# A change to a kernel

A Trainium2 kernel in raw Bass. Each change is traced through the code before it is run; then its result is given, and at the end why.

## The inputs

The reference program's inputs, by name, type and shape:

~~~text
L0_attn_x: float32 [4, 1024, 128]
L0_attn_conv_w: float32 [128, 1, 4]
L0_attn_conv_b: float32 [128]
L0_attn_x_proj_dt_w: float32 [64, 128]
L0_attn_dt_proj_w: float32 [128, 64]
L0_attn_dt_proj_b: float32 [128]
L0_attn_B_proj_w: float32 [16, 128]
L0_attn_C_proj_w: float32 [16, 128]
L0_attn_A_log: float32 [128, 16]
L0_attn_D_param: float32 [128]
L0_ffn_gate_w: float32 [8, 128]
L0_ffn_gate_b: float32 [8]
L0_ffn_w1: float32 [8, 128, 176]
L0_ffn_b1: float32 [8, 176]
L0_ffn_w3: float32 [8, 128, 176]
L0_ffn_b3: float32 [8, 176]
L0_ffn_w2: float32 [8, 176, 128]
L0_ffn_b2: float32 [8, 128]
L0_ffn_sw1: float32 [128, 176]
L0_ffn_sb1: float32 [176]
L0_ffn_sw3: float32 [128, 176]
L0_ffn_sb3: float32 [176]
L0_ffn_sw2: float32 [176, 128]
L0_ffn_sb2: float32 [128]
L0_c: float32 [4, 128]
L0_wmod: float32 [128, 768]
~~~

## The kernel

This version passes the check below. Parts that the changes do not touch are left out, as marked.

~~~python
from contextlib import ExitStack
import concourse.bass as bass
from concourse import mybir
ALU = mybir.AluOpType
ACT = mybir.ActivationFunctionType
AX = mybir.AxisListType
F32 = mybir.dt.float32
BF16 = mybir.dt.bfloat16
U32 = mybir.dt.uint32
F32R = mybir.dt.float32r
HIGH_BITS = 0xFFFFF000
P = 128
CH = 512
SUB = CH // P
NB = 4
L = 1024
NCH = NB * L // CH
NS = 16
TAPS = 4
R = 64
E = 8
H = 176
HR = E * H
HA = HR + H
JR = HR // P
JA = -(-HA // P)
LAST = HA - (JA - 1) * P
EPS = 1e-5
HRING = 4
HP = 3
assert HR % P == 0
def width(j):
    return P if j < JA - 1 else LAST
class Chunk:
    def __init__(self, off, i=None, mult=0):
        self.off, self.i, self.mult = off, i, mult
        self.par = off % 2
    def plus(self, d):
        return Chunk(self.off + d, self.i, self.mult)
    def count(self, per, extra):
        v = self.off * per + extra
        return v if self.i is None else self.i * (self.mult * per) + v
EARLY = 8
SLOT_STATES = {1: 8, 3: 9, 5: 10, 7: 11, 9: 12, 10: 13, 11: 14, 12: 15}
assert EARLY + len(SLOT_STATES) == NS
DECAYS_0, DECAYS_1, DECAYS_2 = 4, 9, 14
AT_HT, AT_CONV, AT_SILU, AT_ENDS, AT_SPLIT, AT_SOFT, AT_MID = 3, 3, 7, 8, 9, 10, 11
ROUTER_STAGES = 14
STEPS = NCH + 2
def ring_order(number):
    scan, experts = number < NCH, number >= 2
    out = [("N", n) for n in range(EARLY)] if scan else []
    for slot in range(1, JA + 1):
        if experts and slot <= JR:
            out.append(("R", slot - 1))
        if scan and slot in SLOT_STATES:
            out.append(("N", SLOT_STATES[slot]))
    return out
def ring_start(number):
    return sum(len(ring_order(n)) for n in range(number))
def adaln_kernel(nc, x, conv_w, conv_b, xdt_w, dt_w, dt_b, b_w, c_w, a_log, d_par, gate_w, gate_b,
# ... lines 62 to 64 left out
    c_dram = nc.dram_tensor("c_scratch", (2, NS, CH), F32).ap()
    with ExitStack() as ctx:
        def sb(name, shape, dt=F32):
            return ctx.enter_context(nc.sbuf_tensor(name, shape, dt))
        def bank(name, dt=F32):
            return ctx.enter_context(nc.psum_tensor(name, [P, CH], dt))
        def sem(name):
            return ctx.enter_context(nc.semaphore(name))
# ... lines 73 to 90 left out
        convw_sb = sb("convw_sb", [P, TAPS])
# ... lines 92 to 113 left out
        x_sb = sb("x_sb", [P, 2, SUB, P])
        stats = sb("stats", [P, 2, SUB, 6])
        mv = sb("mv", [P, 2, SUB, 2])
        ve = sb("ve", [P, 2, SUB])
        half = sb("half", [P, SUB])
        r0 = sb("r0", [P, 2, SUB])
        nt = sb("nt", [P, 2, 2, SUB])
        rstd = sb("rstd", [P, 2, SUB])
        xn = sb("xn", [P, 2, SUB, P])
        h_t = sb("h_t", [P, 2, TAPS - 1 + CH])
        cv = sb("cv", [P, 2, CH])
        e_one, miss = cv[:, 0, :], cv[:, 1, :]
        xc = sb("xc", [P, 2, CH])
        z_abs = sb("z_abs", [P, CH])
        z_pos = sb("z_pos", [P, CH])
# ... lines 129 to 145 left out
        x2, o_sb = mix_work[:, 0:2, :], mix_work[:, 2:4, :]
# ... lines 147 to 178 left out
        misc_t = misc[:, :].rearrange("p (s d) -> p s d", s=SUB)
        names = """w_in wr_in w2_in wm_in vz x_in ones_set id_set idb_set selz sel_s selp sel_e iota_set halo_set
        vecT vec_ready projT proj_ready bcw_ready cond_ready condT condt_ready dtT dtt_ready stepw_ps stepw_ready
        mod_ps mod_ready mod_a mod_b mods_ready aexp_ready aneg_ready b2_a b2_b b2_c b2_ready modp_set modm_set modt_set modg_set
        st1 mv1 ve1 r1 nt1 rstd1 xn1 xnT1 ht_ready halo conv_step conv_ready xc_ready zdt_ready zdt_abs zdt_used
        eneg_ready eone_ready lone_ready lzero_ready miss_ready dt_ready u_ready bcp_ready bhi_ready crow_ready
        brest_ready bmid_ready b_ready c_dram_in decay_ready
        bb_ready ub_done scan_done carry_done cmul acc_step acc_ready
        x_used x2_ready x2_done diag_set mods_b st2 mv2 ve2 r2 nt2 rstd2 xn2 xnT2 h2_ready hh_ready h2s_ready whi_ready wsplit_ready half_set base_ready lg_ready nmax_ready ls_ready
        ge_ready gsum_ready grec_ready score_ready biased_ready top_ready topi_ready topf_ready hot_ready hots_ready
        rw_ready rwh_ready rwr_ready rwm_ready r3_ready rwT_ready rwt_ready
        p3_ready u3_done p1_ready z_done s_done rwb_ready hg_done w2_done v2_ready out_ps out_ready
        st_out"""
        S = {n: sem(n) for n in names.split()}
        (w_in, wr_in, w2_in, wm_in, vz, x_in, ones_set, id_set, idb_set, selz, sel_s, selp, sel_e, iota_set,
         halo_set, vecT, vec_ready, projT, proj_ready, bcw_ready, cond_ready, condT, condt_ready, dtT, dtt_ready,
         stepw_ps, stepw_ready, mod_ps, mod_ready, mod_a, mod_b, mods_ready, aexp_ready, aneg_ready, b2_a, b2_b,
         b2_c, b2_ready, modp_set, modm_set, modt_set, modg_set, st1, mv1, ve1, r1, nt1, rstd1, xn1, xnT1, ht_ready, halo, conv_step,
         conv_ready, xc_ready, zdt_ready, zdt_abs, zdt_used, eneg_ready, eone_ready, lone_ready, lzero_ready, miss_ready,
         dt_ready, u_ready, bcp_ready, bhi_ready, crow_ready, brest_ready, bmid_ready, b_ready,
         c_dram_in, decay_ready, bb_ready, ub_done, scan_done, carry_done, cmul, acc_step, acc_ready,
         x_used, x2_ready, x2_done, diag_set, mods_b, st2, mv2, ve2, r2, nt2, rstd2, xn2, xnT2, h2_ready, hh_ready, h2s_ready, whi_ready, wsplit_ready, half_set, base_ready, lg_ready, nmax_ready,
         ls_ready, ge_ready, gsum_ready, grec_ready, score_ready, biased_ready, top_ready, topi_ready, topf_ready,
         hot_ready, hots_ready, rw_ready, rwh_ready, rwr_ready, rwm_ready, r3_ready, rwT_ready, rwt_ready,
         p3_ready, u3_done, p1_ready, z_done, s_done, rwb_ready, hg_done, w2_done, v2_ready, out_ps,
# ... lines 204 to 206 left out
        def alone(eng):
            eng.nop(nofuse=True)
        def run(eng, step):
            step(0, Chunk(0))
            step(1, Chunk(1))
            with eng.Fori(0, (NCH - 4) // 2) as i:
                step(2, Chunk(2, i, 2))
                step(3, Chunk(3, i, 2))
            for number in range(NCH - 2, STEPS):
                step(number, Chunk(number))
        def stages(number):
            return number < NCH - 1, number < NCH, 1 <= number <= NCH, number >= 2
        @block.sync
        def _(sp):
            def rows(dst, src, s):
                sp.dma_start(dst, src).then_inc(s, 16)
            def one(v):
                return v.rearrange("(a n) -> a n", a=1)
# ... lines 225 to 270 left out
            def step(number, c):
                prep, scan, head, experts = stages(number)
                if prep:
                    load_x(c.plus(1))
                    save_c(c.plus(1))
                    for g in range(4):
                        spread_c(c.plus(1), g)
                if experts:
                    store(c.plus(-2))
            run(sp, step)
        @block.gpsimd
        def _(pool):
# ... lines 283 to 304 left out
            flat = sel_expert[:, :, :].rearrange("r j m -> r (j m)")
            pool.tensor_tensor(flat, sel_part[:, 0, :], sel_part[:, 1, :], ALU.add).then_inc(sel_e, 1)
            pool.wait_ge(sel_e, 1)
            pool.tensor_tensor(flat, flat, sel_part[:, 2, :], ALU.add).then_inc(sel_e, 1)
            pool.memset(half[:, :], -0.5).then_inc(half_set, 1)
            pool.iota(iota_f[:, :], [[1, E]], base=0, channel_multiplier=0,
                      allow_small_or_imprecise_dtypes=True).then_inc(iota_set, 1)
            def state(k, n):
                if n == 1 and (k.i is not None or k.off):
                    pool.wait_ge(acc_step, k.count(NS - 1, 0))
                pool.wait_ge(scan_done, k.count(NS, n + 1))
                if n % 4 == 0:
                    pool.wait_ge(c_in[n // 4], k.count(16, 16))
                h = h_s[:, n % HRING, :]
                if k.par == 0:
                    alone(pool)
                    pool.tensor_copy(carry[:, n:n + 1], h[:, CH - 1:CH]).then_inc(carry_done, 1)
                dst = acc[:, k.par, :] if n == 0 else hc[:, n % 2, :]
                if n >= 3:
                    pool.wait_ge(acc_step, k.count(NS - 1, n - 2))
                pool.tensor_tensor(dst, h, c_all[:, n, :], ALU.mult).then_inc(cmul, 1)
            def add(k, n):
                pool.wait_ge(cmul, k.count(NS, n + 1))
                if n >= 2:
                    pool.wait_ge(acc_step, k.count(NS - 1, n - 1))
                a = acc[:, k.par, :]
                pool.tensor_tensor(a, a, hc[:, n % 2, :], ALU.add).then_inc(acc_step, 1)
            def rsqrt_start(k, which, ve_sem, r_sem):
                pool.wait_ge(ve_sem, k.count(1, 1))
                pool.tensor_tensor(r0[:, which, :], ve[:, which, :], half[:, :], ALU.pow).then_inc(r_sem, 1)
            pool.wait_ge(half_set, 1)
            rsqrt_start(Chunk(0), 0, ve1, r1)
            def step(number, c):
                prep, scan, head, experts = stages(number)
                for n in range(NS):
                    if scan:
                        state(c, n)
                        if n >= 2:
                            add(c, n - 1)
                    if n == 1 and head:
                        rsqrt_start(c.plus(-1), 1, ve2, r2)
                    if n == 3 and prep:
                        rsqrt_start(c.plus(1), 0, ve1, r1)
                if scan:
                    add(c, NS - 1)
            run(pool, step)
        @block.scalar
        def _(act):
# ... lines 353 to 357 left out
            act.dma_start(dt_rows[:, :], dt_w).then_inc(wm_in, 16)
            act.dma_start(convw_sb[:, :], conv_w.rearrange("d a t -> d (a t)")).then_inc(wm_in, 16)
            act.dma_start(alog_sb[:, :], a_log).then_inc(wm_in, 16)
            act.dma_start(gateb_sb[:, :], gate_b.rearrange("(a n) -> a n", a=1).broadcast_to([P, E]))\
# ... lines 362 to 367 left out
            act.activation(a_exp[:, :], alog_sb[:, :], ACT.Exp).then_inc(aexp_ready, 1)
            def load_table(func):
                return act.activation(probe[:, :], some, func)
            def modulate_prep(k):
                act.wait_ge(xnT1, k.count(1, 1))
                act.wait_ge(modp_set, (k.off // 2 + 1) if k.i is None else k.i + k.off // 2 + 1)
                act.activation(h_t[:, k.par, TAPS - 1:], misc[:, :], ACT.Identity, bias=mod_prep[:, 0:1],
                               scale=mod_prep[:, 1:2]).then_inc(ht_ready, 1)
            def conv_silu(k):
                act.wait_ge(conv_ready, k.count(1, 1))
                act.activation(xc[:, k.par, :], cv[:, 1, :], ACT.Silu, bias=vec[:, CONVB:CONVB + 1])\
                   .then_inc(xc_ready, 1)
            def softplus_ends(k):
                bias = vec[:, DTB:DTB + 1]
                act.wait_ge(zdt_ready, k.count(1, 1))
                act.activation(z_abs[:, :], misc[:, :], ACT.Abs, bias=bias).then_inc(zdt_abs, 1)
                act.activation(z_pos[:, :], misc[:, :], ACT.Relu, bias=bias).then_inc(zdt_used, 1)
            def softplus(k):
                act.wait_ge(zdt_abs, k.count(1, 1))
                act.activation(e_neg[:, :], z_abs[:, :], ACT.Exp, scale=-1.0).then_inc(eneg_ready, 1)
                act.wait_ge(eneg_ready, k.count(1, 1))
                act.activation(e_one, e_neg[:, :], ACT.Identity, bias=1.0).then_inc(eone_ready, 1)
                act.wait_ge(eone_ready, k.count(1, 1))
                act.activation(l_one[:, :], e_one, ACT.Ln).then_inc(lone_ready, 1)
            def split_high(k):
                act.wait_ge(bcp_ready, k.count(1, 1))
                act.activation(b_split[:, k.par, :], misc[0:96, :], ACT.Copy).then_inc(bhi_ready, 1)
                act.activation(c_rows[:, :], misc[0:32, :], ACT.Copy).then_inc(crow_ready, 1)
            def split_mid(k):
                act.wait_ge(brest_ready, k.count(1, 1))
                for lo, hi in ((32, 64), (64, 96)):
                    act.activation(b_split[lo:hi, k.par, :], b_rest[lo:hi, :], ACT.Copy).then_inc(bmid_ready, 1)
            def decays(k, first, end):
                if first == 0:
                    act.wait_ge(dt_ready, k.count(1, 1))
                    if k.i is None and k.off == 0:
                        act.wait_ge(mod_ps, 1)
                        act.wait_ge(sel_e, 2)
                for n in range(first, end):
                    if k.i is not None or k.off:
                        act.wait_ge(scan_done, k.count(NS, n + 1 - NS))
                    act.activation(decay[:, n, :], dt_sb[:, :], ACT.Exp, scale=a_neg[:, n:n + 1])\
                       .then_inc(decay_ready, 1)
            def u3_tile(k, j):
                m = width(j)
                act.wait_ge(p3_ready, k.count(JA, j + 1))
                if j >= 2:
                    act.wait_ge(z_done, k.count(JA, j - 1))
                act.activation(u3[0:m, j % 2, :], p3_bank[0:m, :], ACT.Identity, bias=vec[0:m, B3 + j:B3 + j + 1])\
                   .then_inc(u3_done, 1)
# ... lines 418 to 428 left out
            act.wait_ge(aneg_ready, 1)
            some = vec[:, 0:1]
            act.wait_ge(vec_ready, 1)
            modulate_prep(Chunk(0))
            conv_silu(Chunk(0))
            softplus_ends(Chunk(0))
            split_high(Chunk(0))
            split_mid(Chunk(0))
            softplus(Chunk(0))
            def step(number, c):
# ... lines 439 to 443 left out
                    u3_tile(f, 1)
                if head:
                    act.wait_ge(x2_ready, g.count(1, 1))
                    act.wait_ge(st2, g.count(1, 1))
                    act.activation(x2[:, g.par, :], misc[:, :], ACT.Copy).then_inc(x2_done, 1)
                if scan:
                    decays(c, DECAYS_1, DECAYS_2)
                if head:
                    act.wait_ge(modm_set, (g.off // 2 + 1) if g.i is None else g.i + g.off // 2 + 1)
                    act.wait_ge(xnT2, g.count(1, 1))
                    act.activation(h2_t[:, :], misc[:, :], ACT.Identity, bias=mod_head[:, 0:1],
                                   scale=mod_head[:, 1:2]).then_inc(h2_ready, 1)
                if scan:
                    decays(c, DECAYS_2, NS)
                load_table(ACT.Silu)
                for slot in range(1, JA + 1):
                    if experts:
# ... lines 461 to 463 left out
                    if prep:
                        if slot == AT_HT:
                            modulate_prep(p)
                        if slot == AT_SILU:
                            conv_silu(p)
                        if slot == AT_ENDS:
                            softplus_ends(p)
                        if slot == AT_SPLIT:
                            split_high(p)
                    if slot == AT_SOFT and head:
                        act.wait_ge(ls_ready, g.count(1, 1))
                        act.activation(ge[:, :, :], ls[:, :, :], ACT.Exp).then_inc(ge_ready, 1)
                    if slot == AT_SOFT and prep:
# ... lines 477 to 481 left out
                if experts:
                    act.wait_ge(w2_done, f.count(JA, JA))
                    act.activation(v2, y_bank[:, :], ACT.Identity, bias=mod_tail[:, 1:2],
                                   scale=mod_tail[:, 0:1]).then_inc(v2_ready, 1)
                if head:
                    u3_tile(g, 0)
# ... lines 488 to 501 left out
        def _(pe):
# ... lines 503 to 523 left out
            def tok_to_feat(src):
                for s in range(SUB):
                    mm = pe.transpose(misc[:, s * P:(s + 1) * P], src[:, s, :], ident[:, :])
                return mm
            def add_transposed(src, diag, last):
                for s in range(SUB):
                    mm = pe.matmul(misc[:, s * P:(s + 1) * P], src[:, s * P:(s + 1) * P], diag,
                                   start=False, stop=last and s == SUB - 1)
                return mm
            def step_sizes(k):
                pe.wait_ge(xc_ready, k.count(1, 1))
                pe.wait_ge(ht_ready, k.count(1, 1))
                pe.matmul(misc[:, :], step_w[:, :], xc[:, k.par, :], start=True, stop=True).then_inc(zdt_ready, 1)
# ... lines 537 to 556 left out
            def step(number, c):
# ... lines 558 to 572 left out
                def state(n):
                    if not scan:
                        return
                    to = ring("N", n)
                    pe.matmul(to[:, :], sel_state[:, n, :], b_split[:, c.par, :], start=True, stop=True)\
                      .then_inc(bb_ready, 1)
                def weight(j):
                    pe.matmul(ring("R", j)[:, :], sel_expert[:, j, :], rw_t[:, f.par, :], start=True, stop=True)\
                      .then_inc(rwb_ready, 1)
# ... lines 582 to 602 left out
                if head:
                    pe.wait_ge(diag_set, (g.off // 2 + 1) if g.i is None else g.i + g.off // 2 + 1)
                    pe.wait_ge(out_ready, f.count(1, 1) if number > 1 else 1)
                    pe.matmul(misc[:, :], ident[:, :], x_sb[:, g.par, :, :].rearrange("p s d -> p (s d)"),
                              start=True, stop=False).then_inc(x_used, 1)
                    add_transposed(xc[:, g.par, :], gate_diag[:, 1, :], False)
                state(3)
                if experts:
                    experts_in(f, 1)
                if head:
                    pe.wait_ge(acc_step, g.count(NS - 1, NS - 1))
                    add_transposed(acc[:, g.par, :], gate_diag[:, 0, :], True).then_inc(x2_ready, 1)
                state(4)
                state(5)
                if head:
                    pe.wait_ge(xn2, g.count(1, 1))
                    pe.wait_ge(x2_done, g.count(1, 1))
                    tok_to_feat(xn[:, 1, :, :]).then_inc(xnT2, 1)
                for n in range(6, EARLY):
                    state(n)
                if head:
                    pe.wait_ge(h2_ready, g.count(1, 1))
                    for s in range(SUB):
                        mm = pe.matmul(misc[:, s * E:(s + 1) * E], h2_t[:, s * P:(s + 1) * P],
                                       proj_t[:, 2 * NS:2 * NS + E], start=True, stop=True)
                    mm.then_inc(lg_ready, 1)
                for slot in range(1, JA + 1):
                    if experts:
# ... lines 631 to 690 left out
        def _(dve):
# ... lines 692 to 729 left out
            dve.tensor_scalar(mods[:, :, 7], mods[:, :, 6], vec[:, SB2:SB2 + 1], None, ALU.mult)\
               .then_inc(mods_ready, 1)
            dve.tensor_scalar(mods[:, :, 3], mods[:, :, 2], vec[:, DPAR:DPAR + 1], None, ALU.mult).then_inc(mods_b, 1)
            dve.wait_ge(mods_ready, 1)
            dve.wait_ge(mods_b, 1)
            dve.tensor_copy(mod_prep[:, :], mods[:, 0, 0:2]).then_inc(modp_set, 1)
            dve.wait_ge(wm_in, 16 * 13)
            dve.tensor_copy(b2_part[:, 0, :], b2_rows[:, :]).then_inc(b2_a, 1)
            dve.wait_ge(b2_a, 1)
            dve.tensor_tensor(b2_rest[:, :], b2_rows[:, :], b2_part[:, 0, :], ALU.subtract).then_inc(b2_b, 1)
            dve.wait_ge(b2_b, 1)
            dve.tensor_copy(b2_part[:, 1, :], b2_rest[:, :]).then_inc(b2_c, 1)
            dve.wait_ge(b2_c, 1)
            dve.tensor_tensor(b2_part[:, 2, :], b2_rest[:, :], b2_part[:, 1, :], ALU.subtract).then_inc(b2_ready, 1)
            dve.wait_ge(iota_set, 1)
            def moments(k, which, src, s_stats, s_mv, s_ve):
                for s in range(SUB):
                    st = dve.bn_stats(stats[:, which, s, :], src[:, s, :])
                st.then_inc(s_stats, 1)
                dve.wait_ge(s_stats, k.count(1, 1))
                alone(dve)
                for s in range(SUB):
                    ag = dve.bn_aggr(mv[:, which, s, :], stats[:, which, s, :])
                ag.then_inc(s_mv, 1)
                dve.wait_ge(s_mv, k.count(1, 1))
                dve.tensor_scalar(ve[:, which, :], mv[:, which, :, 1], EPS, None, ALU.add).then_inc(s_ve, 1)
            def normalise(k, which, src, s_r, s_nt, s_rstd, s_xn):
                dve.wait_ge(s_r, k.count(1, 1))
                t = nt[:, which, :, :]
                dve.tensor_tensor(t[:, 0, :], r0[:, which, :], r0[:, which, :], ALU.mult).then_inc(s_nt, 1)
                dve.wait_ge(s_nt, k.count(2, 1))
                dve.scalar_tensor_tensor(t[:, 1, :], t[:, 0, :], -0.5, ve[:, which, :], ALU.mult, ALU.mult)\
                   .then_inc(s_nt, 1)
                dve.wait_ge(s_nt, k.count(2, 2))
                dve.scalar_tensor_tensor(rstd[:, which, :], t[:, 1, :], 1.5, r0[:, which, :], ALU.add, ALU.mult)\
                   .then_inc(s_rstd, 1)
                dve.wait_ge(s_rstd, k.count(1, 1))
                for s in range(SUB):
                    ts = dve.tensor_scalar(xn[:, which, s, :], src[:, s, :], mv[:, which, s, 0:1],
                                           rstd[:, which, s:s + 1], ALU.subtract, ALU.mult)
                ts.then_inc(s_xn, 1)
            def prep_moments(k):
                dve.wait_ge(x_in, k.count(16, 16))
                moments(k, 0, x_sb[:, k.par, :, :], st1, mv1, ve1)
            def prep_normalise(k):
                normalise(k, 0, x_sb[:, k.par, :, :], r1, nt1, rstd1, xn1)
            def convolve(k, t):
                h = h_t[:, k.par, :]
                if t == 0:
                    dve.wait_ge(ht_ready, k.count(1, 1))
                    if k.par == 1:
                        dve.tensor_copy(h[:, 0:TAPS - 1], h_t[:, 0, CH:CH + TAPS - 1]).then_inc(halo, 1)
                        dve.wait_ge(halo, (k.off // 2 + 1) if k.i is None else k.i + k.off // 2 + 1)
                    dve.tensor_scalar(cv[:, 0, :], h[:, 0:CH], convw_sb[:, 0:1], None, ALU.mult)\
                       .then_inc(conv_step, 1)
                else:
                    dve.wait_ge(conv_step, k.count(3, t))
                    dve.scalar_tensor_tensor(cv[:, t % 2, :], h[:, t:t + CH], convw_sb[:, t:t + 1],
                                             cv[:, (t - 1) % 2, :], ALU.mult, ALU.add)\
                       .then_inc(conv_step if t < TAPS - 1 else conv_ready, 1)
            def step_miss(k):
                dve.wait_ge(eone_ready, k.count(1, 1))
                dve.scalar_tensor_tensor(miss, e_one, 1.0, e_neg[:, :], ALU.subtract, ALU.subtract)\
                   .then_inc(miss_ready, 1)
            def step_base(k):
                dve.wait_ge(miss_ready, k.count(1, 1))
                dve.tensor_tensor(z_pos[:, :], z_pos[:, :], miss, ALU.subtract).then_inc(base_ready, 1)
            def step_size(k):
                dve.wait_ge(lone_ready, k.count(1, 1))
                dve.scalar_tensor_tensor(l_one[:, :], e_one, 1.0, l_one[:, :], ALU.is_gt, ALU.mult)\
                   .then_inc(lzero_ready, 1)
                dve.wait_ge(base_ready, k.count(1, 1))
                if k.i is not None or k.off:
                    dve.wait_ge(decay_ready, k.count(NS, 0))
                dve.wait_ge(lzero_ready, k.count(1, 1))
                dve.tensor_tensor(dt_sb[:, :], l_one[:, :], z_pos[:, :], ALU.add).then_inc(dt_ready, 1)
            def scan_input(k):
                dve.wait_ge(dt_ready, k.count(1, 1))
                dve.tensor_tensor(u_sb[:, k.par, :], dt_sb[:, :], xc[:, k.par, :], ALU.mult).then_inc(u_ready, 1)
            def b_remainder(k):
                dve.wait_ge(bhi_ready, k.count(1, 1))
                dve.wait_ge(crow_ready, k.count(1, 1))
                dve.tensor_tensor(b_rest[:, :], misc[0:96, :], b_split[:, k.par, :], ALU.subtract)\
                   .then_inc(brest_ready, 1)
            def b_low(k):
                dve.wait_ge(bmid_ready, k.count(2, 2))
                low = b_split[64:96, k.par, :]
                dve.tensor_tensor(low, b_rest[64:96, :], low, ALU.subtract).then_inc(b_ready, 1)
            prep_moments(Chunk(0))
            prep_normalise(Chunk(0))
            for t in range(TAPS):
                convolve(Chunk(0), t)
            b_remainder(Chunk(0))
            b_low(Chunk(0))
            step_miss(Chunk(0))
            step_base(Chunk(0))
            step_size(Chunk(0))
            scan_input(Chunk(0))
            def step(number, c):
# ... lines 829 to 832 left out
                def spread(kind, n):
                    return bc_bank[(start + order.index((kind, n))) % 2]
                def scan_state(n):
                    if not scan:
                        return
                    dve.wait_ge(ub_done, c.count(NS, n + 1))
                    dve.wait_ge(decay_ready, c.count(NS, n + 1))
                    if n >= HRING or number:
                        dve.wait_ge(cmul, c.count(NS, n - HRING + 1))
                    first = 0.0
                    if c.par == 1:
                        dve.wait_ge(carry_done, (c.off // 2 * NS + n + 1) if c.i is None
                                    else c.i * NS + (c.off // 2 * NS + n + 1))
                        first = carry[:, n:n + 1]
                    dve.tensor_tensor_scan(h_s[:, n % HRING, :], decay[:, n, :], in_bank[n % 2][:, :],
                                           first, ALU.mult, ALU.add).then_inc(scan_done, 1)
                def state_input(n):
                    if not scan:
                        return
                    if n == 0:
                        dve.wait_ge(u_ready, c.count(1, 1))
                    dve.wait_ge(bb_ready, c.count(NS, n + 1))
                    if n >= 2 or number:
                        dve.wait_ge(scan_done, c.count(NS, n - 1))
                    dve.tensor_tensor(in_bank[n % 2][:, :], u_sb[:, c.par, :], spread("N", n)[:, :], ALU.mult)\
                       .then_inc(ub_done, 1)
                def hidden(j):
                    if not experts:
                        return
                    m = width(j)
                    dve.wait_ge(u3_done, f.count(JA, j + 1))
                    dve.wait_ge(p1_ready, f.count(JA, j + 1))
                    if j >= 2:
                        dve.wait_ge(s_done, f.count(JA, j - 1))
                    dve.scalar_tensor_tensor(z_sb[0:m, j % 2, :], p1_bank[0:m, :],
                                             vec[0:m, B1 + j:B1 + j + 1], u3[0:m, j % 2, :],
                                             ALU.add, ALU.mult).then_inc(z_done, 1)
# ... lines 870 to 941 left out
                if number % 2 == 1:
                    if head:
                        b = g.off // 2 if g.i is None else g.i + g.off // 2
                        dve.tensor_copy(mod_gate[:, :], mods[:, b, 2:4]).then_inc(modg_set, 1)
                        dve.wait_ge(modg_set, (g.off // 2 + 1) if g.i is None else g.i + g.off // 2 + 1)
                        dve.tensor_scalar(gate_diag[:, 0, :], ident[:, :], mod_gate[:, 0:1], None, ALU.mult)
                        dve.tensor_scalar(gate_diag[:, 1, :], ident[:, :], mod_gate[:, 1:2], None, ALU.mult)\
                           .then_inc(diag_set, 1)
                    if prep:
                        b = p.off // 2 if p.i is None else p.i + p.off // 2
                        dve.tensor_copy(mod_prep[:, :], mods[:, b, 0:2]).then_inc(modp_set, 1)
                state_input(0)
                state_input(1)
# ... lines 955 to 957 left out
                scan_state(1)
                state_input(3)
                scan_state(2)
                if head:
                    dve.wait_ge(x2_ready, g.count(1, 1))
                    moments(g, 1, misc_t, st2, mv2, ve2)
                    if number % 2 == 1:
                        b = g.off // 2 if g.i is None else g.i + g.off // 2
                        dve.tensor_copy(mod_head[:, :], mods[:, b, 4:6]).then_inc(modm_set, 1)
                    elif experts:
                        b = f.off // 2 if f.i is None else f.i + f.off // 2
                        dve.tensor_copy(mod_tail[:, :], mods[:, b, 6:8]).then_inc(modt_set, 1)
                state_input(4)
                scan_state(3)
                if head:
                    dve.wait_ge(x2_done, g.count(1, 1))
                    normalise(g, 1, x2[:, g.par, :].rearrange("p (s d) -> p s d", s=SUB), r2, nt2, rstd2, xn2)
                hidden(1)
                state_input(5)
                if prep:
                    prep_moments(p)
                scan_state(4)
                for n in range(6, EARLY):
                    state_input(n)
                    scan_state(n - 1)
                if prep:
                    prep_normalise(p)
                scan_state(EARLY - 1)
                if head:
                    dve.wait_ge(h2_ready, g.count(1, 1))
                    dve.tensor_scalar(h2_m.bitcast(U32), h2_t[:, :].bitcast(U32), HIGH_BITS, None,
                                      ALU.bitwise_and).then_inc(hh_ready, 1)
                    logits = misc[:, 0:SUB * E].rearrange("p (s e) -> p s e", s=SUB)
                    dve.wait_ge(lg_ready, g.count(1, 1))
                    dve.tensor_reduce(nmax[:, :], logits, AX.X, ALU.max, negate=True).then_inc(nmax_ready, 1)
                    dve.wait_ge(hh_ready, g.count(1, 1))
                    dve.tensor_copy(h2_hi[:, g.par, :], h2_m)
                    dve.tensor_tensor(h2_lo[:, g.par, :], h2_t[:, :], h2_m, ALU.subtract)\
                       .then_inc(h2s_ready, 1)
                    dve.wait_ge(nmax_ready, g.count(1, 1))
                    dve.tensor_tensor(ls[:, :, :], logits, nmax[:, :].unsqueeze(2).broadcast_to([P, SUB, E]),
                                      ALU.add).then_inc(ls_ready, 1)
                if number == 0:
                    dve.wait_ge(w_in, 16 * 4)
# ... lines 1002 to 1010 left out
                for slot in range(1, JA + 1):
# ... lines 1012 to 1023 left out
                        pending = SLOT_STATES[slot]
                        state_input(pending)
                    if prep:
                        if AT_CONV <= slot < AT_CONV + TAPS:
                            convolve(p, slot - AT_CONV)
                        if slot == AT_SOFT:
                            b_remainder(p)
                            step_miss(p)
                            step_base(p)
                        if slot == AT_SOFT + 1:
                            step_size(p)
                            scan_input(p)
                        if slot == AT_MID + 1:
                            b_low(p)
                for stage in range(3 * (JA + 1 - AT_SOFT) - 1, ROUTER_STAGES):
                    router(stage)
            run(dve, step)
_INS = ['L0_attn_x', 'L0_attn_conv_w', 'L0_attn_conv_b', 'L0_attn_x_proj_dt_w', 'L0_attn_dt_proj_w',
# ... lines 1042 to 1045 left out
_OUTS = [((4, 1024, 128), 'float32')]
def kernel(**inputs):
# ... lines 1048 to 1053 left out
    for name in _INS:
        a = _np.ascontiguousarray(inputs[name])
        arrays[f"in_{name}_dram"] = a
        args.append(nc.dram_tensor(f"in_{name}_dram", a.shape, _mybir.dt.from_np(a.dtype), kind="ExternalInput").ap())
    for i, (shape, dtype) in enumerate(_OUTS):
        dt = _mybir.dt.from_np(_np.dtype(dtype))
        args.append(nc.dram_tensor(f"out_{i}_dram", shape, dt, kind="ExternalOutput").ap())
# ... lines 1061 to 1065 left out
~~~

## The check

Each version is built for the chip and then run in the instruction-level simulator with its race detector on. The run must end, and the outputs must be finite and agree with the reference within bounds. A version can fail by a data race, a semaphore race, a deadlock, NaN or inf, wrong values, a read of memory that it has not written, or a refusal by the build. The simulator fills memory that was never written with NaN and refuses most reads of bytes that still belong to an earlier tile.

## Change 1, to the kernel above

~~~diff
--- before.py
+++ after.py
@@ -43,8 +43,9 @@
 EARLY = 8
 SLOT_STATES = {1: 8, 3: 9, 5: 10, 7: 11, 9: 12, 10: 13, 11: 14, 12: 15}
 assert EARLY + len(SLOT_STATES) == NS
-DECAYS_0, DECAYS_1, DECAYS_2 = 4, 9, 14
+DECAYS_0, DECAYS_1, DECAYS_2, DECAYS_3 = 4, 9, 12, 14
 AT_HT, AT_CONV, AT_SILU, AT_ENDS, AT_SPLIT, AT_SOFT, AT_MID = 3, 3, 7, 8, 9, 10, 11
+POOL_BASE = 11
 ROUTER_STAGES = 14
 STEPS = NCH + 2
 def ring_order(number):
@@ -115,10 +116,11 @@
         stats = sb("stats", [P, 2, SUB, 6])
         mv = sb("mv", [P, 2, SUB, 2])
         ve = sb("ve", [P, 2, SUB])
-        half = sb("half", [P, SUB])
+        half = sb("half", [P, 2, SUB])
         r0 = sb("r0", [P, 2, SUB])
         nt = sb("nt", [P, 2, 2, SUB])
         rstd = sb("rstd", [P, 2, SUB])
+        shift = sb("shift", [P, 2, SUB])
         xn = sb("xn", [P, 2, SUB, P])
         h_t = sb("h_t", [P, 2, TAPS - 1 + CH])
         cv = sb("cv", [P, 2, CH])
@@ -180,11 +182,11 @@
         names = """w_in wr_in w2_in wm_in vz x_in ones_set id_set idb_set selz sel_s selp sel_e iota_set halo_set
         vecT vec_ready projT proj_ready bcw_ready cond_ready condT condt_ready dtT dtt_ready stepw_ps stepw_ready
         mod_ps mod_ready mod_a mod_b mods_ready aexp_ready aneg_ready b2_a b2_b b2_c b2_ready modp_set modm_set modt_set modg_set
-        st1 mv1 ve1 r1 nt1 rstd1 xn1 xnT1 ht_ready halo conv_step conv_ready xc_ready zdt_ready zdt_abs zdt_used
+        st_done mv_done ve_done r_done nt_step rstd_done xn1 xnT1 tap0_ready ht_ready halo conv_step conv_ready xc_ready zdt_ready zdt_abs zdt_used
         eneg_ready eone_ready lone_ready lzero_ready miss_ready dt_ready u_ready bcp_ready bhi_ready crow_ready
         brest_ready bmid_ready b_ready c_dram_in decay_ready
         bb_ready ub_done scan_done carry_done cmul acc_step acc_ready
-        x_used x2_ready x2_done diag_set mods_b st2 mv2 ve2 r2 nt2 rstd2 xn2 xnT2 h2_ready hh_ready h2s_ready whi_ready wsplit_ready half_set base_ready lg_ready nmax_ready ls_ready
+        x_used x2_ready x2_done diag_set mods_b xn2 xnT2 h2_ready hh_ready h2s_ready whi_ready wsplit_ready half_set base_ready lg_ready nmax_ready ls_ready
         ge_ready gsum_ready grec_ready score_ready biased_ready top_ready topi_ready topf_ready hot_ready hots_ready
         rw_ready rwh_ready rwr_ready rwm_ready r3_ready rwT_ready rwt_ready
         p3_ready u3_done p1_ready z_done s_done rwb_ready hg_done w2_done v2_ready out_ps out_ready
@@ -193,11 +195,11 @@
         (w_in, wr_in, w2_in, wm_in, vz, x_in, ones_set, id_set, idb_set, selz, sel_s, selp, sel_e, iota_set,
          halo_set, vecT, vec_ready, projT, proj_ready, bcw_ready, cond_ready, condT, condt_ready, dtT, dtt_ready,
          stepw_ps, stepw_ready, mod_ps, mod_ready, mod_a, mod_b, mods_ready, aexp_ready, aneg_ready, b2_a, b2_b,
-         b2_c, b2_ready, modp_set, modm_set, modt_set, modg_set, st1, mv1, ve1, r1, nt1, rstd1, xn1, xnT1, ht_ready, halo, conv_step,
+         b2_c, b2_ready, modp_set, modm_set, modt_set, modg_set, st_done, mv_done, ve_done, r_done, nt_step, rstd_done, xn1, xnT1, tap0_ready, ht_ready, halo, conv_step,
          conv_ready, xc_ready, zdt_ready, zdt_abs, zdt_used, eneg_ready, eone_ready, lone_ready, lzero_ready, miss_ready,
          dt_ready, u_ready, bcp_ready, bhi_ready, crow_ready, brest_ready, bmid_ready, b_ready,
          c_dram_in, decay_ready, bb_ready, ub_done, scan_done, carry_done, cmul, acc_step, acc_ready,
-         x_used, x2_ready, x2_done, diag_set, mods_b, st2, mv2, ve2, r2, nt2, rstd2, xn2, xnT2, h2_ready, hh_ready, h2s_ready, whi_ready, wsplit_ready, half_set, base_ready, lg_ready, nmax_ready,
+         x_used, x2_ready, x2_done, diag_set, mods_b, xn2, xnT2, h2_ready, hh_ready, h2s_ready, whi_ready, wsplit_ready, half_set, base_ready, lg_ready, nmax_ready,
          ls_ready, ge_ready, gsum_ready, grec_ready, score_ready, biased_ready, top_ready, topi_ready, topf_ready,
          hot_ready, hots_ready, rw_ready, rwh_ready, rwr_ready, rwm_ready, r3_ready, rwT_ready, rwt_ready,
          p3_ready, u3_done, p1_ready, z_done, s_done, rwb_ready, hg_done, w2_done, v2_ready, out_ps,
@@ -306,7 +308,7 @@
             pool.tensor_tensor(flat, sel_part[:, 0, :], sel_part[:, 1, :], ALU.add).then_inc(sel_e, 1)
             pool.wait_ge(sel_e, 1)
             pool.tensor_tensor(flat, flat, sel_part[:, 2, :], ALU.add).then_inc(sel_e, 1)
-            pool.memset(half[:, :], -0.5).then_inc(half_set, 1)
+            pool.memset(half[:, :, :], -0.5).then_inc(half_set, 1)
             pool.iota(iota_f[:, :], [[1, E]], base=0, channel_multiplier=0,
                       allow_small_or_imprecise_dtypes=True).then_inc(iota_set, 1)
             def state(k, n):
@@ -329,22 +331,26 @@
                     pool.wait_ge(acc_step, k.count(NS - 1, n - 1))
                 a = acc[:, k.par, :]
                 pool.tensor_tensor(a, a, hc[:, n % 2, :], ALU.add).then_inc(acc_step, 1)
-            def rsqrt_start(k, which, ve_sem, r_sem):
-                pool.wait_ge(ve_sem, k.count(1, 1))
-                pool.tensor_tensor(r0[:, which, :], ve[:, which, :], half[:, :], ALU.pow).then_inc(r_sem, 1)
+            def rsqrt_start(steps, lo, hi):
+                pool.wait_ge(ve_done, steps)
+                pool.tensor_tensor(r0[:, lo:hi, :], ve[:, lo:hi, :], half[:, lo:hi, :], ALU.pow).then_inc(r_done, 1)
+            def step_base(k):
+                pool.wait_ge(miss_ready, k.count(1, 1))
+                pool.tensor_tensor(z_pos[:, :], z_pos[:, :], miss, ALU.subtract).then_inc(base_ready, 1)
             pool.wait_ge(half_set, 1)
-            rsqrt_start(Chunk(0), 0, ve1, r1)
+            rsqrt_start(1, 0, 1)
+            step_base(Chunk(0))
             def step(number, c):
                 prep, scan, head, experts = stages(number)
-                for n in range(NS):
+                for n in range(NS if prep or head else 0):
                     if scan:
                         state(c, n)
                         if n >= 2:
                             add(c, n - 1)
-                    if n == 1 and head:
-                        rsqrt_start(c.plus(-1), 1, ve2, r2)
-                    if n == 3 and prep:
-                        rsqrt_start(c.plus(1), 0, ve1, r1)
+                    if n == 2:
+                        rsqrt_start(c.count(1, 2), 0 if prep else 1, 2 if head else 1)
+                    if n == POOL_BASE and prep:
+                        step_base(c.plus(1))
                 if scan:
                     add(c, NS - 1)
             run(pool, step)
@@ -368,7 +374,21 @@
             act.activation(a_exp[:, :], alog_sb[:, :], ACT.Exp).then_inc(aexp_ready, 1)
             def load_table(func):
                 return act.activation(probe[:, :], some, func)
+            def normalise(which, src, steps, done):
+                act.wait_ge(rstd_done, steps)
+                for s in range(SUB):
+                    ac = act.activation(xn[:, which, s, :], src[:, s, :], ACT.Identity,
+                                        bias=shift[:, which, s:s + 1], scale=rstd[:, which, s:s + 1])
+                ac.then_inc(done, 1)
+            def first_tap(k):
+                h = h_t[:, k.par, :]
+                act.wait_ge(ht_ready, k.count(1, 1))
+                if k.par == 1:
+                    act.wait_ge(halo, (k.off // 2 + 1) if k.i is None else k.i + k.off // 2 + 1)
+                act.activation(cv[:, 0, :], h[:, 0:CH], ACT.Identity, scale=convw_sb[:, 0:1]).then_inc(tap0_ready, 1)
             def modulate_prep(k):
+                if k.par == 1:
+                    act.activation(h_t[:, 1, 0:TAPS - 1], h_t[:, 0, CH:CH + TAPS - 1], ACT.Copy).then_inc(halo, 1)
                 act.wait_ge(xnT1, k.count(1, 1))
                 act.wait_ge(modp_set, (k.off // 2 + 1) if k.i is None else k.i + k.off // 2 + 1)
                 act.activation(h_t[:, k.par, TAPS - 1:], misc[:, :], ACT.Identity, bias=mod_prep[:, 0:1],
@@ -429,7 +449,9 @@
             act.wait_ge(aneg_ready, 1)
             some = vec[:, 0:1]
             act.wait_ge(vec_ready, 1)
+            normalise(0, x_sb[:, 0, :, :], 2, xn1)
             modulate_prep(Chunk(0))
+            first_tap(Chunk(0))
             conv_silu(Chunk(0))
             softplus_ends(Chunk(0))
             split_high(Chunk(0))
@@ -444,17 +466,24 @@
                     u3_tile(f, 1)
                 if head:
                     act.wait_ge(x2_ready, g.count(1, 1))
-                    act.wait_ge(st2, g.count(1, 1))
+                    act.wait_ge(st_done, c.count(1, 2))
                     act.activation(x2[:, g.par, :], misc[:, :], ACT.Copy).then_inc(x2_done, 1)
                 if scan:
                     decays(c, DECAYS_1, DECAYS_2)
+                if head:
+                    act.wait_ge(x2_done, g.count(1, 1))
+                    normalise(1, x2[:, g.par, :].rearrange("p (s d) -> p s d", s=SUB), c.count(2, 4), xn2)
+                if scan:
+                    decays(c, DECAYS_2, DECAYS_3)
+                if prep:
+                    normalise(0, x_sb[:, p.par, :, :], c.count(2, 4), xn1)
                 if head:
                     act.wait_ge(modm_set, (g.off // 2 + 1) if g.i is None else g.i + g.off // 2 + 1)
                     act.wait_ge(xnT2, g.count(1, 1))
                     act.activation(h2_t[:, :], misc[:, :], ACT.Identity, bias=mod_head[:, 0:1],
                                    scale=mod_head[:, 1:2]).then_inc(h2_ready, 1)
                 if scan:
-                    decays(c, DECAYS_2, NS)
+                    decays(c, DECAYS_3, NS)
                 load_table(ACT.Silu)
                 for slot in range(1, JA + 1):
                     if experts:
@@ -464,6 +493,7 @@
                     if prep:
                         if slot == AT_HT:
                             modulate_prep(p)
+                            first_tap(p)
                         if slot == AT_SILU:
                             conv_silu(p)
                         if slot == AT_ENDS:
@@ -742,58 +772,48 @@
             dve.wait_ge(b2_c, 1)
             dve.tensor_tensor(b2_part[:, 2, :], b2_rest[:, :], b2_part[:, 1, :], ALU.subtract).then_inc(b2_ready, 1)
             dve.wait_ge(iota_set, 1)
-            def moments(k, which, src, s_stats, s_mv, s_ve):
+            def moments_start(which, src):
                 for s in range(SUB):
                     st = dve.bn_stats(stats[:, which, s, :], src[:, s, :])
-                st.then_inc(s_stats, 1)
-                dve.wait_ge(s_stats, k.count(1, 1))
+                return st
+            def moments_end(steps, lo, hi):
+                dve.wait_ge(st_done, steps)
                 alone(dve)
-                for s in range(SUB):
-                    ag = dve.bn_aggr(mv[:, which, s, :], stats[:, which, s, :])
-                ag.then_inc(s_mv, 1)
-                dve.wait_ge(s_mv, k.count(1, 1))
-                dve.tensor_scalar(ve[:, which, :], mv[:, which, :, 1], EPS, None, ALU.add).then_inc(s_ve, 1)
-            def normalise(k, which, src, s_r, s_nt, s_rstd, s_xn):
-                dve.wait_ge(s_r, k.count(1, 1))
-                t = nt[:, which, :, :]
-                dve.tensor_tensor(t[:, 0, :], r0[:, which, :], r0[:, which, :], ALU.mult).then_inc(s_nt, 1)
-                dve.wait_ge(s_nt, k.count(2, 1))
-                dve.scalar_tensor_tensor(t[:, 1, :], t[:, 0, :], -0.5, ve[:, which, :], ALU.mult, ALU.mult)\
-                   .then_inc(s_nt, 1)
-                dve.wait_ge(s_nt, k.count(2, 2))
-                dve.scalar_tensor_tensor(rstd[:, which, :], t[:, 1, :], 1.5, r0[:, which, :], ALU.add, ALU.mult)\
-                   .then_inc(s_rstd, 1)
-                dve.wait_ge(s_rstd, k.count(1, 1))
-                for s in range(SUB):
-                    ts = dve.tensor_scalar(xn[:, which, s, :], src[:, s, :], mv[:, which, s, 0:1],
-                                           rstd[:, which, s:s + 1], ALU.subtract, ALU.mult)
-                ts.then_inc(s_xn, 1)
-            def prep_moments(k):
-                dve.wait_ge(x_in, k.count(16, 16))
-                moments(k, 0, x_sb[:, k.par, :, :], st1, mv1, ve1)
-            def prep_normalise(k):
-                normalise(k, 0, x_sb[:, k.par, :, :], r1, nt1, rstd1, xn1)
+                for which in range(lo, hi):
+                    for s in range(SUB):
+                        ag = dve.bn_aggr(mv[:, which, s, :], stats[:, which, s, :])
+                ag.then_inc(mv_done, 1)
+            def variance(steps, lo, hi):
+                dve.wait_ge(mv_done, steps)
+                dve.tensor_scalar(ve[:, lo:hi, :], mv[:, lo:hi, :, 1], EPS, None, ALU.add).then_inc(ve_done, 1)
+            def newton_1(steps, lo, hi):
+                dve.wait_ge(r_done, steps)
+                dve.tensor_tensor(nt[:, lo:hi, 0, :], r0[:, lo:hi, :], r0[:, lo:hi, :], ALU.mult).then_inc(nt_step, 1)
+            def newton_2(steps, lo, hi):
+                dve.wait_ge(nt_step, 2 * steps - 1)
+                dve.scalar_tensor_tensor(nt[:, lo:hi, 1, :], nt[:, lo:hi, 0, :], -0.5, ve[:, lo:hi, :],
+                                         ALU.mult, ALU.mult).then_inc(nt_step, 1)
+            def newton_3(steps, lo, hi):
+                dve.wait_ge(nt_step, 2 * steps)
+                dve.scalar_tensor_tensor(rstd[:, lo:hi, :], nt[:, lo:hi, 1, :], 1.5, r0[:, lo:hi, :],
+                                         ALU.add, ALU.mult).then_inc(rstd_done, 1)
+            def shifts(steps, lo, hi):
+                dve.wait_ge(rstd_done, 2 * steps - 1)
+                dve.scalar_tensor_tensor(shift[:, lo:hi, :], mv[:, lo:hi, :, 0], -1.0, rstd[:, lo:hi, :],
+                                         ALU.mult, ALU.mult).then_inc(rstd_done, 1)
             def convolve(k, t):
                 h = h_t[:, k.par, :]
-                if t == 0:
-                    dve.wait_ge(ht_ready, k.count(1, 1))
-                    if k.par == 1:
-                        dve.tensor_copy(h[:, 0:TAPS - 1], h_t[:, 0, CH:CH + TAPS - 1]).then_inc(halo, 1)
-                        dve.wait_ge(halo, (k.off // 2 + 1) if k.i is None else k.i + k.off // 2 + 1)
-                    dve.tensor_scalar(cv[:, 0, :], h[:, 0:CH], convw_sb[:, 0:1], None, ALU.mult)\
-                       .then_inc(conv_step, 1)
+                if t == 1:
+                    dve.wait_ge(tap0_ready, k.count(1, 1))
                 else:
-                    dve.wait_ge(conv_step, k.count(3, t))
-                    dve.scalar_tensor_tensor(cv[:, t % 2, :], h[:, t:t + CH], convw_sb[:, t:t + 1],
-                                             cv[:, (t - 1) % 2, :], ALU.mult, ALU.add)\
-                       .then_inc(conv_step if t < TAPS - 1 else conv_ready, 1)
+                    dve.wait_ge(conv_step, k.count(2, t - 1))
+                dve.scalar_tensor_tensor(cv[:, t % 2, :], h[:, t:t + CH], convw_sb[:, t:t + 1],
+                                         cv[:, (t - 1) % 2, :], ALU.mult, ALU.add)\
+                   .then_inc(conv_step if t < TAPS - 1 else conv_ready, 1)
             def step_miss(k):
                 dve.wait_ge(eone_ready, k.count(1, 1))
                 dve.scalar_tensor_tensor(miss, e_one, 1.0, e_neg[:, :], ALU.subtract, ALU.subtract)\
                    .then_inc(miss_ready, 1)
-            def step_base(k):
-                dve.wait_ge(miss_ready, k.count(1, 1))
-                dve.tensor_tensor(z_pos[:, :], z_pos[:, :], miss, ALU.subtract).then_inc(base_ready, 1)
             def step_size(k):
                 dve.wait_ge(lone_ready, k.count(1, 1))
                 dve.scalar_tensor_tensor(l_one[:, :], e_one, 1.0, l_one[:, :], ALU.is_gt, ALU.mult)\
@@ -815,14 +835,15 @@
                 dve.wait_ge(bmid_ready, k.count(2, 2))
                 low = b_split[64:96, k.par, :]
                 dve.tensor_tensor(low, b_rest[64:96, :], low, ALU.subtract).then_inc(b_ready, 1)
-            prep_moments(Chunk(0))
-            prep_normalise(Chunk(0))
-            for t in range(TAPS):
+            dve.wait_ge(x_in, 16)
+            moments_start(0, x_sb[:, 0, :, :]).then_inc(st_done, 1)
+            for part in (moments_end, variance, newton_1, newton_2, newton_3, shifts):
+                part(1, 0, 1)
+            for t in range(1, TAPS):
                 convolve(Chunk(0), t)
             b_remainder(Chunk(0))
             b_low(Chunk(0))
             step_miss(Chunk(0))
-            step_base(Chunk(0))
             step_size(Chunk(0))
             scan_input(Chunk(0))
             def step(number, c):
@@ -958,9 +979,18 @@
                 scan_state(1)
                 state_input(3)
                 scan_state(2)
+                lo, hi = 0 if prep else 1, 2 if head else 1
+                normed = prep or head
+                if prep:
+                    dve.wait_ge(x_in, p.count(16, 16))
+                    st = moments_start(0, x_sb[:, p.par, :, :])
                 if head:
                     dve.wait_ge(x2_ready, g.count(1, 1))
-                    moments(g, 1, misc_t, st2, mv2, ve2)
+                    st = moments_start(1, misc_t)
+                if normed:
+                    st.then_inc(st_done, 1)
+                steps = c.count(1, 2)
+                if head:
                     if number % 2 == 1:
                         b = g.off // 2 if g.i is None else g.i + g.off // 2
                         dve.tensor_copy(mod_head[:, :], mods[:, b, 4:6]).then_inc(modm_set, 1)
@@ -968,21 +998,27 @@
                         b = f.off // 2 if f.i is None else f.i + f.off // 2
                         dve.tensor_copy(mod_tail[:, :], mods[:, b, 6:8]).then_inc(modt_set, 1)
                 state_input(4)
+                if normed:
+                    moments_end(steps, lo, hi)
                 scan_state(3)
-                if head:
-                    dve.wait_ge(x2_done, g.count(1, 1))
-                    normalise(g, 1, x2[:, g.par, :].rearrange("p (s d) -> p s d", s=SUB), r2, nt2, rstd2, xn2)
+                if normed:
+                    variance(steps, lo, hi)
                 hidden(1)
                 state_input(5)
-                if prep:
-                    prep_moments(p)
                 scan_state(4)
-                for n in range(6, EARLY):
-                    state_input(n)
-                    scan_state(n - 1)
-                if prep:
-                    prep_normalise(p)
-                scan_state(EARLY - 1)
+                if normed:
+                    newton_1(steps, lo, hi)
+                state_input(6)
+                if normed:
+                    newton_2(steps, lo, hi)
+                scan_state(5)
+                if normed:
+                    newton_3(steps, lo, hi)
+                state_input(7)
+                if normed:
+                    shifts(steps, lo, hi)
+                scan_state(6)
+                scan_state(7)
                 if head:
                     dve.wait_ge(h2_ready, g.count(1, 1))
                     dve.tensor_scalar(h2_m.bitcast(U32), h2_t[:, :].bitcast(U32), HIGH_BITS, None,
@@ -1024,17 +1060,16 @@
                         pending = SLOT_STATES[slot]
                         state_input(pending)
                     if prep:
-                        if AT_CONV <= slot < AT_CONV + TAPS:
+                        if slot == AT_MID + 1:
+                            b_low(p)
+                        if AT_CONV < slot < AT_CONV + TAPS:
                             convolve(p, slot - AT_CONV)
                         if slot == AT_SOFT:
                             b_remainder(p)
                             step_miss(p)
-                            step_base(p)
                         if slot == AT_SOFT + 1:
                             step_size(p)
                             scan_input(p)
-                        if slot == AT_MID + 1:
-                            b_low(p)
                 for stage in range(3 * (JA + 1 - AT_SOFT) - 1, ROUTER_STAGES):
                     router(stage)
             run(dve, step)
~~~

### Trace

1. The hunks in order:
- Constants: `DECAYS_3` and `POOL_BASE = 11` are added.
- Buffers: `half` grows to [P, 2, SUB] and `shift` is new, tens of bytes per partition.
- Semaphores: `st1`/`st2` and their kin merge into `st_done`, `mv_done`, `ve_done`, `r_done`, `nt_step`, `rstd_done`. `tap0_ready` is new.
- Pool: one `rsqrt_start` at `n == 2` covers both norms, and `step_base` arrives at `n == 11`.
- ACT: gains `normalise`, `first_tap` and the halo copy. Decays are split at 12.
- DVE helpers: `moments`/`normalise` become `moments_start`, `moments_end`, `variance`, `newton_1..3`, `shifts`. `convolve` starts at tap 1 and `step_base` is gone.
- DVE step: these parts are interleaved with `state_input` and `scan_state`. In the source text, the `b_low` block moves ahead of the tap's; their slots stay the same.
- No hunk touches the PE block.

2. Do the merged counts hold? The prologue brings `ve_done` to 1 and `rstd_done` to 2. Step 0 (prep only) waits `c.count(1, 2)` = 2. A middle step with i = 0, off 2 waits 4. Step NCH = 8 has head only and waits 10. Steps 0 to 8 each add one, giving 1 + 9 = 10. Step 9 has neither prep nor head, and Pool's range is then 0. `nt_step` is awaited at 2·steps−1 and 2·steps, and it rises by two per step. ACT's `c.count(2, 4)` gives 4, 6, ..., 20 against `rstd_done` = 2 + 2·(s+1). All agree. The slices `lo, hi` on Pool and DVE use the same two expressions: 0:1 at step 0, 0:2 from 1 to 6, and 1:2 at 7 and 8.

3. Are the new small operands written before they are read? `half[:, lo:hi, :]` follows the memset and `pool.wait_ge(half_set, 1)`. `shift` is written by `shifts` before ACT passes `rstd_done`. `nt[:, lo:hi, 0, :]` is written by `newton_1` and read after the `nt_step` wait. The value `rstd*x + (-mean*rstd)` equals the old `(x-mean)*rstd`. ACTIVATE takes scale and bias as per-partition [128, 1] operands, as the Trainium skill states in "ScalarE: Activation LUTs". These operands are legal.

4. Does `first_tap` on ACT overwrite `e_one` = `cv[:, 0, :]` while DVE still reads it? The last DVE reader for chunk c is the `is_gt` operation, which increments `lzero_ready`. DVE waits on that before `dt_ready`. ACT waits `dt_ready` in `decays(c, 0, ...)` before slot 3 of chunk c's step, where `first_tap(p)` writes. The overwrite is ordered. Tap counts: `conv_step` now rises twice per chunk (t = 1, 2), and the waits `k.count(2, t - 1)` are 1 and 2 for chunk 0, then 3 and 4 for chunk 1. They match.

5. Does `convw_sb` reach ACT in time? DVE passes `dve.wait_ge(wm_in, 16 * 13)` before its moments, and ACT's first `normalise` waits on `rstd_done`, which DVE raises later. The total number of `wm_in` transfers is partly left out. The zero halo of chunk 0 is also set in left-out lines.

6. Halo copy: for parity 1, ACT reads `h_t[:, 0, CH:CH+3]`, which ACT wrote for the previous chunk and then awaited through `ht_ready` in `first_tap`. It overwrites `h_t[:, 1, 0:3]`, whose last DVE reader (chunk k−2, tap 3) raised `conv_ready`, awaited by ACT in `conv_silu`. Both accesses are ordered.

7. `step_base` on Pool: it reads `z_pos` and `miss` after `miss_ready`. DVE raises that after `eone_ready`, and ACT raises `eone_ready` behind its Relu into `z_pos`. DVE's `step_size` waits `base_ready` before using `z_pos`. At n = 11 Pool has needed `scan_done` up to state 11. `SLOT_STATES` puts state 11's input at slot 7. Its scan call lies in left-out lines, so its position against `step_size` at slot 11 cannot be fully traced.

8. The removed DVE `x2_done` wait guarded the read of `x2`, which is now read by ACT after its own `x2_done` wait. `bn_stats` of `misc_t` against ACT's copy is held by `act.wait_ge(st_done, c.count(1, 2))`. The single increment comes from the head's last `bn_stats`.

9. Is the new spread of the norm over DVE's queue compatible with PE's unchanged order? Take step 1, where scan, prep and head are all true. From `state(3)` on, PE runs:
- `state(3)`, the `acc_step` wait, `x2_ready`, `state(4)`, `state(5)`;
- `pe.wait_ge(xn2, g.count(1, 1))`, which is `xn2 >= 1`;
- then `x2_done`, the transposes, and only after them `for n in range(6, EARLY): state(n)`.

Chunk 0's states raised `bb_ready` to 16. With states 0 to 5 issued it stands at 22 while PE waits for `xn2`.

10. Who raises `xn2` to 1? Only ACT does, in `normalise(1, ..., c.count(2, 4), xn2)`, which first needs `rstd_done >= 6`. The prologue gives 2 and step 0 gives 4. Step 1's `newton_3` gives 5 and its `shifts` gives 6.

11. Where does DVE issue those? Its order is `newton_1`, `state_input(6)`, `newton_2`, `scan_state(5)`, `newton_3`, `state_input(7)`, `shifts`. `state_input(6)` contains `dve.wait_ge(bb_ready, c.count(NS, n + 1))` = 16 + 7 = 23. That increment comes from PE's `state(6)`, which sits behind the `xn2` wait.

12. The cycle is: DVE at `state_input(6)` needs `bb_ready` 23; PE needs `xn2` 1; ACT needs `rstd_done` 6; DVE raises that only after `state_input(6)` and `state_input(7)`. Could `state(6)` come earlier in left-out PE lines? The printed loop issues states 6 and 7 once each. Sixteen `bb_ready` increments per step match `c.count(NS, ...)`, so an extra early one would break the count. In the old code DVE ran the whole of `normalise(g, 1, ...)` before `state_input(5)`, so `xn2` rose without state 6.

13. Can anything reach the cycle differently in step 0? There head is false, so PE has no `xn2` wait, states 6 and 7 are issued, and `shifts` runs. Chunk 0 therefore passes step 0. Pool in step 1 does raise `r_done`: `rsqrt_start` at n = 2 needs `ve_done` 3, which `variance` gives after `scan_state(3)`. That scan needs only `cmul` 16, so this side does not block earlier.

14. Ranking: no unordered access was found in the printed lines before step 1. The four-way wait in step 1 depends on no timing, since each engine follows its own queue and no other increment of `xn2`, `rstd_done` or `bb_ready` can fill in. The forecast is a hang in the first step with a head.

Verdict before the run: it deadlocks (chance of passing: 3 in 100).

### Result

The version deadlocked.

~~~text
DeadlockException: Deadlock detected!
simulate(): machine quiescent with 15 timeline(s) still parked — deadlock:
  Core 0: ACT waits for DVE, DVE waits for PE, PE waits for ACT.
  The program has branches, so an instruction said to be still to come may never run.
  Core 0: ACT is stuck at I-1239 (Activation, kernel.py:380): rstd_done (Sem147) is 4 and must b
~~~

## Trying a fix

Steps 9 to 12 found it. The message shows `rstd_done` (Sem147) at 4, the value before step 1; its target is cut off, but line 380 is `normalise`. PE must issue states 6 and 7 before waiting for `xn2`; this keeps the change's DVE interleaving.

~~~diff
--- before.py
+++ after.py
@@ -645,10 +645,10 @@
                 state(4)
                 state(5)
+                for n in range(6, EARLY):
+                    state(n)
                 if head:
                     pe.wait_ge(xn2, g.count(1, 1))
                     pe.wait_ge(x2_done, g.count(1, 1))
                     tok_to_feat(xn[:, 1, :, :]).then_inc(xnT2, 1)
-                for n in range(6, EARLY):
-                    state(n)
                 if head:
                     pe.wait_ge(h2_ready, g.count(1, 1))
~~~

PE reaches `state(6)` and `state(7)` without `xn2`. Any bank-reuse wait in the left-out `ring` likely needs at most `state_input(5)`, which DVE issues before `state_input(6)`. DVE then reaches `shifts`, and ACT can raise `xn2`. Bank order and `bb_ready` counts stay the same. The remaining risk is a fault hidden so far: left-out scan calls around Pool's `step_base`, or an ordering that rested on the removed DVE waits. The printed counts and later overwrites agree, so passing is likely. Chance of passing: 85 in 100.

The patched version passed the check.

The run confirms that issuing states 6 and 7 ahead of the `xn2` wait ends the hang; the patched version was not run on a chip. The patch cures the fault and keeps the whole change. It gives up PE's freedom to start the head's transposes before those two states. "PE must issue states 6 and 7" is too strong: DVE could instead run `newton_1` to `shifts` before `state_input(6)`, less interleaved. The forecast guessed at `ring` and other left-out lines.

## Why change 1 failed

The deciding rule comes from the code: each engine runs its queue in order, so a wait can be met only by an increment that does not itself stand behind that wait. Before the change DVE ran the head's whole `normalise` ahead of `state_input(5)`, so the late place of states 6 and 7 on PE did no harm. A chip would hang too: the Trainium skill, in "Debugging Trainium Hangs", lists an unsatisfiable set of semaphore waits as a cause. No chip run shows it.

The trace in hindsight. Steps 9 to 12 decided it. Three side remarks are false. Step 6 calls tap 3 the last DVE reader of `h_t[:, 1, 0:3]`, but `h[:, t:t + CH]` with t = 3 starts at column 3. The last reader is tap 2; tap 3 waits for it through `conv_step` and then raises `conv_ready`, so the ordering stands. Step 14 speaks of a "four-way wait", but the ring has three engines: ACT, DVE and PE. Step 13 says "That scan needs only `cmul` 16". In step 1 `scan_state(3)` also waits for `ub_done` 20, `decay_ready` 20 and `carry_done` 4; none of these depends on `state(6)`, so the cycle stands.

Step 4 rested on a left-out `decays` call and step 7 on left-out scan calls. Step 5 left open the `wm_in` total and the chunk 0 halo. The pass of the patched version, with these lines the same, speaks for all of them in the simulator. The trace named no second fault, and the run showed none.

To carry over. When work that feeds another engine is moved behind later waits on its own queue, list what those waits need and check that no engine issues an increment they need behind a wait that depends on that same work, directly or through other engines. Here an engine whose code the change left alone closed the cycle.
